# A change to a kernel

A Trainium2 kernel in raw Bass. Each change is traced through the code before it is run; then its result is given, and at the end why.

## The inputs

From the reference program:

~~~python
kernel_name = 'mk_adaln_attn_ffn_d2_seqx_r4_0ed9b6'
~~~

The reference program's inputs, by name, type and shape:

~~~text
x: float32 [4, 512, 512]
fside_BxSxS_0: float32 [4, 512, 512]
cond_512: float32 [4, 128]
L0_cond_w: float32 [512]
L0_cond_u: float32 [512]
L0_attn_Wq: float32 [512, 2048]
L0_attn_Wk: float32 [512, 2048]
L0_attn_Wv: float32 [512, 2048]
L0_attn_Wg: float32 [512, 48]
L0_attn_Wo: float32 [2048, 512]
L0_cond2_w: float32 [512]
L0_cond2_u: float32 [512]
L0_ffn_router_w: float32 [8, 512]
L0_ffn_gate_w: float32 [8, 352, 512]
L0_ffn_up_w: float32 [8, 352, 512]
L0_ffn_down_w: float32 [8, 512, 352]
L1_cond_w: float32 [512]
L1_cond_u: float32 [512]
L1_attn_w_attn: float32 [512, 1536]
L1_attn_b_attn: float32 [1536]
L1_attn_w_proj: float32 [512, 512]
L1_attn_b_proj: float32 [512]
L1_cond2_w: float32 [512]
L1_cond2_u: float32 [512]
L1_ffn_W0: float32 [2048, 512]
L1_ffn_bias0: float32 [2048]
L1_ffn_W1: float32 [512, 2048]
L1_ffn_bias1: float32 [512]
~~~

## The kernel

This version passes the check below. Parts that the changes do not touch are left out, as marked.

~~~python
from contextlib import ExitStack
import numpy as np
import concourse.bass as bass
from concourse import mybir
ALU = mybir.AluOpType
ACT = mybir.ActivationFunctionType
AX = mybir.AxisListType.X
F32 = mybir.dt.float32
F16 = mybir.dt.float16
BF16 = mybir.dt.bfloat16
I32 = mybir.dt.int32
P = 128
B, T, C = 4, 512, 512
CC = C // P
TT = T // P
# ... lines 16 to 26 left out
E, I = 8, 352
KI = (I + P - 1) // P
NT = B * TT
# ... lines 30 to 32 left out
WSCALE = 64.0
class Tally:
    def __init__(self, sem, start=0):
        self.sem, self.n, self.base = sem, start, 0
# ... lines 37 to 47 left out
        self.nc, self.ctx, self.d = nc, ctx, dram
    def sem(self, name):
        return self.nc.alloc_semaphore(name=name)
# ... lines 51 to 53 left out
    nc, ctx = k.nc, k.ctx
    k.ident = ctx.enter_context(nc.sbuf_tensor("ident", [P, P], F32))
    k.ident_b = ctx.enter_context(nc.sbuf_tensor("ident_b", [P, P], BF16))
    k.causal_b = ctx.enter_context(nc.sbuf_tensor("causal_b", [P, P], BF16))
    k.slot = ctx.enter_context(nc.sbuf_tensor("slot", [P, NT], I32))
    k.weight = ctx.enter_context(nc.sbuf_tensor("weight", [P, NT], F32))
# ... lines 60 to 74 left out
    def __init__(self, k, ctx, name, tiles, slots, raws=1, apart=None):
        nc = k.nc
        self.k, self.tiles, self.raws, self.apart = k, tiles, raws, apart
        def sb(n, s):
            return ctx.enter_context(nc.sbuf_tensor(f"{name}_{n}", s, F32))
# ... lines 80 to 87 left out
        self.stored = [k.sem(f"{name}_stored{i}") for i in range(slots)]
        self.loaded = [k.sem(f"{name}_loaded{i}") for i in range(tiles)]
# ... lines 90 to 95 left out
    def act_load(self, act, tile, b, c, units_done):
        src = self.source(b, c)
        if units_done is not None:
            act.wait_ge(self.s["eukv"], units_done)
        act.dma_start(self.kt[tile][:], src).then_inc(self.loaded[tile], 16)
# ... lines 101 to 194 left out
def wkv_setup(k):
    nc, d, ctx = k.nc, k.d, k.ctx
# ... lines 197 to 199 left out
    with ExitStack() as tmp:
        def sb(n, s):
            return tmp.enter_context(nc.sbuf_tensor("ws_" + n, s, F32))
# ... lines 203 to 206 left out
        less, inv = sb("less", [P, B, UNITS]), sb("inv", [P, B, UNITS])
        loaded, act_step, step = k.sem("ws_loaded"), k.sem("ws_act_step"), Tally(k.sem("ws_dve_step"))
        with nc.Block() as block:
            @block.sync
            def _(sp):
                sp.dma_start(wu[:], d["wu"]).then_inc(loaded, 16)
                sp.dma_start(cond[:].rearrange("p b n -> p (b n)"),
                             d["cond"].partition_broadcast(P)).then_inc(loaded, 16)
# ... lines 215 to 248 left out
def layer0_attn(k):
    nc, d = k.nc, k.d
    G = H0 // CC
    with ExitStack() as ctx:
        def sb(n, s, dt=F32):
            return ctx.enter_context(nc.sbuf_tensor("a0_" + n, s, dt))
        zeros = sb("zeros", [P, C])
        wraw = sb("wraw", [P, 3, CC, D0])
        w16 = sb("w16", [P, 2, 2, 3, CC, D0], F16)
# ... lines 258 to 263 left out
        yf = sb("yf", [P, T])
        y16 = sb("y16", [P, 2, CC, T], F16)
        ynext = sb("ynext", [P, 2, CC, T], F16)
        of = sb("of", [P, T])
# ... lines 268 to 292 left out
        ps = [ctx.enter_context(nc.psum_tensor(f"ps0_s{i}", [P, 512], F32)) for i in range(3)]
        psq = [ctx.enter_context(nc.psum_tensor(f"ps0_q{i}", [P, 512], F32)) for i in range(2)]
        psv = ctx.enter_context(nc.psum_tensor("ps0_v", [P, 512], F32))
        pso = ctx.enter_context(nc.psum_tensor("ps0_o", [P, 512], F32))
# ... lines 297 to 331 left out
        kept = nc.dram_tensor("wqkv0_split", [H0 + 1] + list(w16.shape[:1]) + list(w16.shape[2:]), F16)
        def pairs(b, c, i):
            return b * (H0 // 2) + c * (G // 2) + (i // 2 + 1)
        def run(eng, group, last, after_first=lambda: None):
# ... lines 336 to 353 left out
        with nc.Block() as block:
# ... lines 355 to 359 left out
                def keep(h, i):
                    dst = kept[bass.ds(h, 1)].rearrange("a p m k c n -> p (a m) k c n")
                    sp.dma_start(dst, w16[:, i]).then_inc(s[f"w_kept{i}"], 16)
# ... lines 363 to 451 left out
                def y_low(c, n):
                    pool.wait_ge(s["yhi"], n + 1)
                    pool.tensor_tensor(ynew(1, c, n), yf[:], ynew(0, c, n), ALU.subtract).then_inc(s["ylo"], 1)
# ... lines 455 to 477 left out
                        pool.sem_inc(s["y_here"], 16)
# ... lines 479 to 520 left out
                def y_log(n):
                    act.wait_ge(s["x_loaded"], n * 16 + 16)
                    if not (isinstance(n, int) and n == 0):
                        act.wait_ge(s["yf"], n)
                    act.activation(sg[:], xc[:], ACT.Exp, scale=-1.0).then_inc(s["sig_step"], 1)
                    act.wait_ge(s["sig_step"], n + 1)
                    act.activation(sg[:], sg[:], ACT.Ln, bias=1.0).then_inc(s["sig"], 1)
                def y_invert(n):
                    act.wait_ge(s["lsum"], n + 1)
                    act.activation(sg[:], sg[:], ACT.Exp, scale=-1.0).then_inc(s["inv"], 1)
                def y_high(c, n):
                    act.wait_ge(s["yf"], n + 1)
                    act.activation(ynew(0, c, n), yf[:], ACT.Copy).then_inc(s["yhi"], 1)
# ... lines 534 to 728 left out
            def _(dve):
                dve.sem_inc(s["acc"], 1)
                def log_sum(n, u):
                    dve.wait_ge(s["sig"], n + 1)
                    dve.wait_ge(wkv.s["ln"], u + 1)
                    guarded_log(dve, sg[:], wkv.nl[0][:, 1, :], sg[:]).then_inc(s["lsum"], 1)
                def condition(n, b, c):
                    dve.wait_ge(s["inv"], n + 1)
                    if not (isinstance(n, int) and n == 0):
                        dve.wait_ge(s["ylo"], n)
                    conditioned(dve, yf[:], wkv.nl[0][:, 0, :], wkv.constant("fomd", b, c * LAYERS),
                                sg[:]).then_inc(s["yf"], 1)
# ... lines 741 to 814 left out
                def group(b, c, first, output_before):
                    u, u1 = group_units(b, c)
                    bn, it = (b + 1) % B, b * CC + c
                    for i in range(G):
# ... lines 819 to 846 left out
                        if i == 1 and not final(b):
                            log_sum((b + 1) * CC + c, u)
# ... lines 849 to 867 stand in the diff
    with ExitStack() as ctx:
        def sb(n, s, dt=F32):
            return ctx.enter_context(nc.sbuf_tensor("mr_" + n, s, dt))
        wr = sb("wr", [P, CC, E])
        xt = sb("xt", [P, 2, CC, T])
# ... lines 873 to 876 left out
        first = sb("first", [P, E])
# ... lines 878 to 880 left out
        prior = sb("prior", [P, P])
# ... lines 882 to 894 left out
        chosen, upto, over = (after_loads(i * 256, E, NT) for i in range(2, 5))
# ... lines 896 to 903 left out
        x_loaded = [k.sem(f"mr_x_loaded{i}") for i in range(2)]
        nl_loaded = [k.sem(f"mr_nl_loaded{c}") for c in range(CC)]
        with nc.Block() as block:
            @block.sync
            def _(sp):
                sp.dma_start(wr[:], d["router"]).then_inc(s["router"], 16)
                for b in range(B):
                    if b >= 2:
                        sp.wait_ge(s["rows_ps"], (b - 1) * TT)
                    sp.dma_start(xt[:, b % 2], d["x1"][b].rearrange("c p n -> p c n")).then_inc(x_loaded[b % 2], 16)
                    for c in range(CC):
# ... lines 915 to 923 stand in the diff
# ... lines 924 to 991 left out
            def _(dve):
# ... lines 993 to 1042 left out
                dve.tensor_copy(k.slot[:], slotf[:]).then_inc(s["slots"], 1)
                then(dve.tensor_tensor(past, tile_no[:], ends[:].unsqueeze(1).to_broadcast([P, SLOT_TILES, E]),
                                       ALU.is_ge))
# ... lines 1046 to 1052 stand in the diff
            return ctx.enter_context(nc.sbuf_tensor("me_" + n, s, dt))
        xin = sb("xin", [P, 2, C])
        xT = sb("xT", [P, 2, C])
        sg = sb("sg", [P, I])
        gs = sb("gs", [P, I])
# ... lines 1058 to 1063 stand in the diff
        psa = ctx.enter_context(nc.psum_tensor("pse_a", [P, 512], F32))
        psd = ctx.enter_context(nc.psum_tensor("pse_d", [P, 512], F32))
        s = {n: k.sem("me_" + n) for n in (
            "experts", "x0", "x1", "x_ps", "xT", "gate", "up", "sig_step", "sig", "gated", "a", "a_pad", "a_ps", "aT", "down", "y", "stored0",
            "stored1")}
        last = SLOT_TILES - 1
        LAYER = 2
        UNITS = B * CC
# ... lines 1072 to 1077 left out
        with nc.Block() as block:
            @block.sync
            def _(sp):
                def load(j):
                    if j >= 2:
                        sp.wait_ge(s["x_ps"], j - 1)
                    sp.dma_start(xin[:, j % 2, :], d["slot_x"][j * P:(j + 1) * P, :]).then_inc(s[f"x{j % 2}"], 16)
                def store(j):
                    sp.wait_ge(s["y"], j + 1)
# ... lines 1087 to 1092 stand in the diff
                    store(j)
                for i in range(2):
# ... lines 1095 to 1109 stand in the diff
                def turn_x(j):
# ... lines 1111 to 1153 left out
            def _(act):
# ... lines 1155 to 1157 left out
                def sigmoid(j):
# ... lines 1159 to 1165 left out
                    act.activation(sg[:], sg[:], ACT.Exp, scale=-1.0).then_inc(s["sig"], 1)
                def sums(i):
                    u, step = divmod(i, 4)
                    if step == 0 and u + 1 < UNITS:
                        wkv.act_prepare(act, (u + 1) % 2, u + 1, (u + 1) // 2 + 1)
                    if step == 1 and u + 2 < UNITS:
                        wkv.act_load(act, u % 2, (u + 2) // CC, (u + 2) % CC, u + 1)
                    if step == 3:
                        wkv.act_log(act, u, u % 2, *unit(u), u // 2)
# ... lines 1175 to 1180 stand in the diff
                take_x(1)
                for j in range(1, SLOT_TILES):
                    sigmoid(j)
# ... lines 1184 to 1189 stand in the diff
            def _(dve):
# ... lines 1191 to 1221 left out
                for j in range(1, SLOT_TILES):
# ... lines 1223 to 1228 left out
                        mul(j)
# ... lines 1230 to 1340 stand in the diff
        bp = sb("bp", [P, CC])
# ... lines 1342 to 1345 left out
        yf = sb("yf", [P, T])
        y16 = sb("y16", [P, 2, CC, T], F16)
# ... lines 1348 to 1362 left out
        ot16 = sb("ot16", [P, 2, CC, T], F16)
        x3 = sb("x3", [P, CC, T])
# ... lines 1365 to 1372 stand in the diff
        PARTS = ((0, 0), (0, 1), (1, 0))
        wkv = Wkv(k, ctx, "wkv3", 1, 1)
        LAYER = 3
        AHEAD = CC + 1
        UNITS = 2 * CC
# ... lines 1378 to 1385 left out
        def cols(t, j, lo=0, hi=None):
            bank, c0 = score_columns(j)
            hi = P * (j + 1) if hi is None else hi
# ... lines 1389 to 1394 stand in the diff
            @block.sync
            def _(sp):
                def xg(b, c, n):
                    x = d["x2"][bass.ds(b, 1), c].rearrange("a p n -> (a p) n")
                    nl = d["numlog"][2, bass.ds(b, 1), c].rearrange("a p m n -> (a p) m n")
                    if not (isinstance(n, int) and n == CC):
# ... lines 1401 to 1410 stand in the diff
                    sp.wait_ge(s["x3"], b * CC + CC)
                    sp.dma_start(dst, x3[:]).then_inc(s["x3_stored"], 16)
# ... lines 1413 to 1419 left out
                def batch(b, first):
                    for q in range(CC):
                        for kind in range(2):
                            stack(b * CC + q + 1, q + 1, kind)
                        bn, cn = chunk_after(b, q, AHEAD + 1)
# ... lines 1425 to 1445 stand in the diff
                store(B - 1)
                sp.wait_ge(s["x3_stored"], 16 * B)
                sp.wait_ge(s["x_loaded"], 32 * (B * CC + AHEAD + 1 - CC))
                sp.wait_ge(s["stacked"], (B * CC + 1) * 16 * 6)
            @block.gpsimd
            def _(pool):
                def y_low(c, n):
                    pool.wait_ge(s["yhi"], n + 1)
                    y = y_of(n)
                    pool.tensor_tensor(y[:, 1, c, :], yf[:], y[:, 0, c, :], ALU.subtract).then_inc(s["ylo"], 1)
                def v_low(n, q):
                    pool.wait_ge(s["vhi"], n + 1)
                    pool.tensor_tensor(v16[:, q % 2, 1], vf[:], v16[:, q % 2, 0], ALU.subtract).then_inc(s["vlo"], 1)
                def qk_low(n, kind):
# ... lines 1460 to 1473 stand in the diff
                        if q % 2 == 0 and (q or not first):
# ... lines 1475 to 1483 stand in the diff
                            wkv.pool_eukv(pool, 0, unit(b, q)[0])
                batch(0, True)
                with pool.Fori(1, B) as b:
# ... lines 1487 to 1489 left out
            def _(act):
# ... lines 1491 to 1497 stand in the diff
                    act.activation(sg[:, side, :], x, ACT.Exp, scale=-1.0).then_inc(s["sig_step"], 1)
                    act.wait_ge(s["sig_step"], n + 1)
                    act.activation(sg[:, side, :], sg[:, side, :], ACT.Ln, bias=1.0).then_inc(s["sig"], 1)
                def y_invert(n, side):
                    act.wait_ge(s["lsum"], n + 1)
                    act.activation(sg[:, side, :], sg[:, side, :], ACT.Exp, scale=-1.0).then_inc(s["inv"], 1)
                def y_high(c, n):
                    act.wait_ge(s["yf"], n + 1)
                    act.activation(y_of(n)[:, 0, c, :], yf[:], ACT.Copy).then_inc(s["yhi"], 1)
# ... lines 1507 to 1531 left out
                def turned_high(h, i):
                    for bank, width in ((0, 512), (1, 512), (2, 256)):
                        act.wait_ge(s["turned"], h * 3 + bank + 1)
                        act.activation(t16[:, i % 2, 0, bank, 0:width], ps[i % 2][bank][:, 0:width],
                                       ACT.Copy).then_inc(s["thi"], 1)
                act.preload_act_table_set("natural_log_exp_and_others")
# ... lines 1538 to 1553 stand in the diff
                        for i in range(HPC):
                            h = b * H1 + (q * HPC + i)
                            if i == 1 and (q or not first):
# ... lines 1557 to 1568 stand in the diff
                                if q % 2:
                                    wkv.act_load(act, 0, *unit_after(b, q)[1], unit_after(b, q)[0])
# ... lines 1571 to 1581 stand in the diff
                batch(0, True)
# ... lines 1583 to 1588 left out
                act.wait_ge(wkv.stored[0], 16 * UNITS)
# ... lines 1590 to 1607 stand in the diff
                    a, b = ((qkf[0:D1, 0], qkf[0:D1, 1]) if i == 0 else
# ... lines 1609 to 1616 left out
                def turn(h, i):
                    pe.wait_ge(s["expd"], h * TT + TT)
                    for bank, tiles in ((0, (0,)), (1, (1, 3)), (2, (2,))):
                        for m in tiles:
                            _, c0 = turned_columns(m)
# ... lines 1622 to 1624 left out
                        mm.then_inc(s["turned"], 1)
# ... lines 1626 to 1631 stand in the diff
# ... lines 1632 to 1642 left out
                def output(co):
                    for c in range(CC):
                        for n, (op, wpart) in enumerate(PARTS):
# ... lines 1646 to 1653 stand in the diff
                project_v(0, 0)
                scores(0, 0, 0)
                def batch(b, first):
                    for q in range(CC):
                        it = b * CC + q
                        qn = (q + 1) % CC
                        for i in range(HPC):
# ... lines 1661 to 1668 stand in the diff
# ... lines 1669 to 1694 left out
                            if i == 1:
# ... lines 1696 to 1699 left out
                                project_qk(it + 1, qn, 1)
# ... lines 1701 to 1706 stand in the diff
# ... lines 1707 to 1719 left out
            def _(dve):
                def numlog(n):
                    return nl0[:, n] if isinstance(n, int) and n < CC else nlc[:]
                def log_sum(n, side):
                    dve.wait_ge(s["sig"], n + 1)
                    if isinstance(n, int) and n < CC:
                        dve.wait_ge(s["first_nl"], 16)
                    guarded_log(dve, sg[:, side, :], numlog(n)[:, 1, :], sg[:, side, :]).then_inc(s["lsum"], 1)
                def condition(n, side, b, c):
                    dve.wait_ge(s["inv"], n + 1)
                    if not (isinstance(n, int) and n == 0):
                        dve.wait_ge(s["ylo"], n)
                    conditioned(dve, yf[:], numlog(n)[:, 0, :], wkv_at(b, c), sg[:, side, :]).then_inc(s["yf"], 1)
# ... lines 1733 to 1766 left out
                def output(b, co):
                    dve.wait_ge(s["proj"], b * CC + co + 1)
                    if co == 0:
# ... lines 1770 to 1789 stand in the diff
                        for i in range(HPC):
# ... lines 1791 to 1800 left out
                            if last_output:
# ... lines 1802 to 1810 stand in the diff
# ... lines 1811 to 1818 left out
                            if i >= 2 and q % 2:
# ... lines 1820 to 1825 stand in the diff
# ... lines 1826 to 1832 left out
def layer1_ffn(k):
    nc, d = k.nc, k.d
    with ExitStack() as ctx:
        def sb(n, s, dt=F32):
            return ctx.enter_context(nc.sbuf_tensor("f_" + n, s, dt))
        NQ = 4
        HN, CN = F // NQ, C // NQ
# ... lines 1840 to 1842 left out
        w1 = sb("w1", [P, 2, NQ, NF, CN], F16)
        b0 = sb("b0", [P, NF])
        b1 = sb("b1", [P, CC])
        xt = sb("xt", [P, 2, CC, T])
        nl = sb("nl", [P, CC, 2, T])
        yf = sb("yf", [P, CC, T])
# ... lines 1849 to 1859 left out
        UNITS = (B - FIRST) * CC
# ... lines 1861 to 1865 left out
        def split_piece(i, part):
            return w0[:, part, i] if i < NQ else w1[:, part, i - NQ]
# ... lines 1868 to 1908 left out
            def _(pool):
                for u in range(UNITS):
                    wkv.pool_prepare(pool, u, u)
                    if u % CC == 0:
                        pool.wait_ge(s["y"], (FIRST + u // CC) * CC)
                    wkv.join(pool, u, 0, 0)
# ... lines 1915 to 2062 left out
    inv = np.float32(1.0) / np.float32(10000.0) ** (np.arange(half, dtype=np.float32) / np.float32(half))
# ... lines 2064 to 2066 left out
    scale = np.float32(D0 ** -0.5)
# ... lines 2068 to 2077 left out
    down = np.zeros((E, KI * P, C), np.float32)
# ... lines 2079 to 2126 left out
~~~

## The check

Each version is built for the chip and then run in the instruction-level simulator with its race detector on. The run must end, and the outputs must be finite and agree with the reference within bounds. A version can fail by a data race, a semaphore race, a deadlock, NaN or inf, wrong values, a read of memory that it has not written, or a refusal by the build. The simulator fills memory that was never written with NaN and refuses most reads of bytes that still belong to an earlier tile.

## Change 1, to the kernel above

~~~diff
--- before.py
+++ after.py
@@ -849,19 +849,24 @@
                 rope(0, 0)
                 rope(0, 1)
                 run(dve, group, lambda: [output(B * CC - 1, co, B * CC) for co in range(CC)])
+EARLY = 6
+EARLY_PIECES = 6
 class ExpertWeights:
     def __init__(self, k, ctx):
         self.gate_up = ctx.enter_context(k.nc.sbuf_tensor("gate_up", [P, E, 2, CC, I], F32))
         self.down = ctx.enter_context(k.nc.sbuf_tensor("down", [P, E, KI, C], F32))
         self.loaded = [k.sem(f"expert_loaded{e}") for e in range(E)]
+        self.d = k.d
+    def load(self, sp, e):
+        sp.dma_start(self.gate_up[:, e], self.d["gate_up"][:, e]).then_inc(self.loaded[e], 16)
+        sp.dma_start(self.down[:, e], self.d["down"][:, e]).then_inc(self.loaded[e], 16)
 def moe_and_attention(k):
-    with ExitStack() as ctx:
-        w = ExpertWeights(k, ctx)
-        moe_route(k, w)
-        moe_experts(k, w)
-    with ExitStack() as ctx:
-        w = Layer1Weights(k, ctx)
-        moe_combine(k, w)
+    with ExitStack() as outer:
+        with ExitStack() as ctx:
+            experts = ExpertWeights(k, ctx)
+            moe_route(k, experts)
+            w = Layer1Weights(k, outer)
+            moe_experts(k, experts, w)
         layer1_attn(k, w)
 def moe_route(k, w):
     nc, d = k.nc, k.d
@@ -915,9 +920,8 @@
                         if b:
                             sp.wait_ge(s["y"], (b - 1) * CC + c + 1)
                         sp.dma_start(nl[:, c], d["numlog"][1, b, c]).then_inc(nl_loaded[c], 16)
-                for e in range(E):
-                    sp.dma_start(w.gate_up[:, e], d["gate_up"][:, e]).then_inc(w.loaded[e], 16)
-                    sp.dma_start(w.down[:, e], d["down"][:, e]).then_inc(w.loaded[e], 16)
+                for e in range(EARLY):
+                    w.load(sp, e)
             @block.gpsimd
             def _(pool):
                 pool.memset(ones[:], 1.0).then_inc(s["const"], 1)
@@ -1046,7 +1050,7 @@
                 then(dve.tensor_reduce(expertf[:], past, AX, ALU.add))
                 then(dve.tensor_scalar(expertf[:], expertf[:], float(E - 1), None, ALU.min))
                 then(dve.tensor_copy(k.tile_expert[:], expertf[:]))
-def moe_experts(k, w):
+def moe_experts(k, w, w1):
     nc, d = k.nc, k.d
     with ExitStack() as ctx:
         def sb(n, s, dt=F32):
@@ -1058,6 +1062,7 @@
         a = sb("a", [P, 2, KI * P])
         aT = sb("aT", [P, KI * P])
         yo = sb("yo", [P, 2, C])
+        raw = sb("raw", [P, CC, P])
         psx = ctx.enter_context(nc.psum_tensor("pse_x", [P, 512], F32))
         psg = ctx.enter_context(nc.psum_tensor("pse_g", [P, 512], F32))
         psu = ctx.enter_context(nc.psum_tensor("pse_u", [P, 512], F32))
@@ -1087,6 +1092,8 @@
                     sp.dma_start(d["slot_y"][j * P:(j + 1) * P, :], yo[:, j % 2, :]).then_inc(s[f"stored{j % 2}"], 16)
                 load(0)
                 load(1)
+                for e in range(EARLY, E):
+                    w.load(sp, e)
                 for j in range(SLOT_TILES):
                     if j + 2 <= SLOT_TILES:
                         load(j + 2)
@@ -1095,15 +1102,21 @@
                     sp.wait_ge(s[f"stored{i}"], 16 * ((SLOT_TILES + 1 - i) // 2))
             @block.gpsimd
             def _(pool):
-                for e in range(E):
+                def ready(e):
                     pool.wait_ge(w.loaded[e], 32)
                     pool.sem_inc(s["experts"], 1)
+                for e in range(EARLY):
+                    ready(e)
                 wkv.pool_ekv(pool, 0, 0)
+                for e in range(EARLY, E):
+                    ready(e)
                 for u in range(UNITS):
                     wkv.pool_eukv(pool, u % 2, u)
                     if u + 1 < UNITS:
                         wkv.pool_ekv(pool, (u + 1) % 2, u + 1)
                     wkv.join(pool, u, u % 2, u // 2)
+                    if u % 2 and u // 2 < EARLY_PIECES:
+                        w1.pool_low(pool, raw, u // 2)
             @block.tensor
             def _(pe):
                 pe.wait_ge(s["a_pad"], 1)
@@ -1175,6 +1188,7 @@
                         wkv.act_store(act, u, u % 2, LAYER, u // CC, u % CC)
                 for tile in range(2):
                     wkv.act_load(act, tile, 0, tile, None)
+                w1.act_load(act, raw, 0)
                 take_x(0)
                 wkv.act_prepare(act, 0, 0, 1)
                 sigmoid(0)
@@ -1184,6 +1198,11 @@
                     take_x(j + 1)
                     for i in scans(j):
                         sums(i)
+                    p, step = divmod(j - 2, 3)
+                    if step == 0 and p < EARLY_PIECES:
+                        w1.act_split(act, raw, p)
+                    if step == 2 and p + 1 < EARLY_PIECES:
+                        w1.act_load(act, raw, p + 1)
                 for slot in range(2):
                     act.wait_ge(wkv.stored[slot], 16 * (UNITS // 2))
             @block.vector
@@ -1230,111 +1249,44 @@
                     out(j - 1)
                 take_a(last)
                 out(last)
-def moe_combine(k, w):
-    nc, d = k.nc, k.d
-    with ExitStack() as ctx:
-        def sb(n, s, dt=F32):
-            return ctx.enter_context(nc.sbuf_tensor("mc_" + n, s, dt))
-        got = sb("got", [P, NT, C])
-        yw = sb("yw", [P, 2, C])
-        xt = sb("xt", [P, 2, CC, T])
-        ps = [ctx.enter_context(nc.psum_tensor(f"psc_{i}", [P, 512], F32)) for i in range(2)]
-        s = {n: k.sem("mc_" + n) for n in ("x0", "x1", "weighted", "turned", "x2", "stored")}
-        gathered = [k.sem(f"mc_gathered{b}") for b in range(B)]
-        with nc.Block() as block:
-            @block.gpsimd
-            def _(pool):
-                for i in range(NT):
-                    pool.indirect_dma_start(got[:, i, :], None, d["slot_y"],
-                                            bass.IndirectOffsetOnAxis(ap=k.slot[:, i:i + 1], axis=0)
-                                            ).then_inc(gathered[i // TT], 16)
-                w.pool_split(pool)
-            @block.scalar
-            def _(act):
-                w.act_split(act)
-            @block.sync
-            def _(sp):
-                for b in range(B):
-                    if b >= 2:
-                        sp.wait_ge(s["stored"], 16 * (b - 1))
-                    sp.dma_start(xt[:, b % 2], d["x1"][b].rearrange("c p n -> p c n")).then_inc(s[f"x{b % 2}"], 16)
-                    if b >= 1:
-                        sp.wait_ge(s["x2"], TT * b)
-                        sp.dma_start(d["x2"][b - 1].rearrange("c p n -> p c n"), xt[:, (b - 1) % 2]).then_inc(s["stored"], 16)
-                sp.wait_ge(s["x2"], TT * B)
-                sp.dma_start(d["x2"][B - 1].rearrange("c p n -> p c n"), xt[:, (B - 1) % 2]).then_inc(s["stored"], 16)
-                sp.wait_ge(s["stored"], 16 * B)
-            @block.tensor
-            def _(pe):
-                for i in range(NT):
-                    pe.wait_ge(s["weighted"], i + 1)
-                    if i >= 2:
-                        pe.wait_ge(s["x2"], i - 1)
-                    for c in range(CC):
-                        mm = pe.transpose(ps[i % 2][:, c * P:(c + 1) * P], yw[:, i % 2, c * P:(c + 1) * P], k.ident[:])
-                    mm.then_inc(s["turned"], 1)
-            @block.vector
-            def _(dve):
-                def weigh(i):
-                    dve.wait_ge(gathered[i // TT], 16 * TT)
-                    if i >= 2:
-                        dve.wait_ge(s["turned"], i - 1)
-                    dve.tensor_scalar(yw[:, i % 2, :], got[:, i, :], k.weight[:, i:i + 1], None,
-                                      ALU.mult).then_inc(s["weighted"], 1)
-                weigh(0)
-                for i in range(NT):
-                    if i + 1 < NT:
-                        weigh(i + 1)
-                    b, t = divmod(i, TT)
-                    if t == 0:
-                        dve.wait_ge(s[f"x{b % 2}"], 16 * (b // 2 + 1))
-                    dve.wait_ge(s["turned"], i + 1)
-                    x = xt[:, b % 2, :, t * P:(t + 1) * P]
-                    dve.tensor_tensor(x, ps[i % 2][:].rearrange("p (c n) -> p c n", c=CC), x, ALU.add).then_inc(s["x2"], 1)
 class Layer1Weights:
+    KINDS = 3
     def __init__(self, k, ctx):
-        def sb(n, s, dt=F32):
-            return ctx.enter_context(k.nc.sbuf_tensor("w1_" + n, s, dt))
         self.k = k
-        self.raw = sb("raw", [P, 2, 3, CC, P])
-        self.w16 = sb("w16", [P, 2, CC, 3, CC, P], F16)
-        self.wp = sb("wp", [P, CC, C])
-        self.wp16 = sb("wp16", [P, 2, CC, C], F16)
-        self.s = {n: k.sem("w1_" + n) for n in ("raw0", "raw1", "w64", "whi", "wlo")}
-    def act_split(self, act):
-        s, d = self.s, self.k.d
-        def load(n):
-            if n < CC:
-                if n >= 2:
-                    act.wait_ge(s["wlo"], n - 1)
-                act.dma_start(self.raw[:, n % 2], d["wqkv1"][n]).then_inc(s[f"raw{n % 2}"], 16)
-        act.dma_start(self.wp[:], d["wp1"]).then_inc(s["raw0"], 16)
-        load(0)
-        load(1)
-        for n in range(CC):
-            act.wait_ge(s[f"raw{n % 2}"], (n // 2 + 1 + (n % 2 == 0)) * 16)
-            src = self.raw[:, n % 2]
-            act.activation(src, src, ACT.Copy, scale=WSCALE).then_inc(s["w64"], 1)
-            act.wait_ge(s["w64"], n + 1)
-            act.activation(self.w16[:, 0, n], src, ACT.Copy).then_inc(s["whi"], 1)
-            load(n + 2)
-        act.activation(self.wp[:], self.wp[:], ACT.Copy, scale=WSCALE).then_inc(s["w64"], 1)
-        act.wait_ge(s["w64"], CC + 1)
-        act.activation(self.wp16[:, 0], self.wp[:], ACT.Copy).then_inc(s["whi"], 1)
-    def pool_split(self, pool):
-        s = self.s
-        for n in range(CC):
-            pool.wait_ge(s["whi"], n + 1)
-            pool.tensor_tensor(self.w16[:, 1, n], self.raw[:, n % 2], self.w16[:, 0, n],
-                               ALU.subtract).then_inc(s["wlo"], 1)
-        pool.wait_ge(s["whi"], CC + 1)
-        pool.tensor_tensor(self.wp16[:, 1], self.wp[:], self.wp16[:, 0], ALU.subtract).then_inc(s["wlo"], 1)
+        self.w16 = []
+        self.s = {n: k.sem("w1_" + n) for n in ("raw", "w64", "whi", "wlo")}
+        for n in range(CC // 2):
+            self.add(ctx, n, "right")
+    def add(self, ctx, n, side):
+        self.w16.append(ctx.enter_context(
+            self.k.nc.sbuf_tensor(f"w1_w16_{n}", [P, 2, self.KINDS, CC, P], F16, side=side)))
+    def part(self, p, part):
+        return self.w16[p // self.KINDS][:, part, p % self.KINDS]
+    def act_load(self, act, raw, p):
+        if p:
+            act.wait_ge(self.s["wlo"], p)
+        act.dma_start(raw[:], self.k.d["wqkv1"][p // self.KINDS][:, p % self.KINDS]).then_inc(self.s["raw"], 16)
+    def act_split(self, act, raw, p):
+        act.wait_ge(self.s["raw"], p * 16 + 16)
+        act.activation(raw[:], raw[:], ACT.Copy, scale=WSCALE).then_inc(self.s["w64"], 1)
+        act.wait_ge(self.s["w64"], p + 1)
+        act.activation(self.part(p, 0), raw[:], ACT.Copy).then_inc(self.s["whi"], 1)
+    def pool_low(self, pool, raw, p):
+        pool.wait_ge(self.s["whi"], p + 1)
+        pool.tensor_tensor(self.part(p, 1), raw[:], self.part(p, 0), ALU.subtract).then_inc(self.s["wlo"], 1)
 def layer1_attn(k, w):
     nc, d = k.nc, k.d
     with ExitStack() as ctx:
         def sb(n, s, dt=F32):
             return ctx.enter_context(nc.sbuf_tensor("a1_" + n, s, dt))
-        w16, wp16 = w.w16, w.wp16
+        for n in range(CC // 2, CC):
+            w.add(ctx, n, "left")
+        w16 = w.w16
+        wp16 = sb("wp16", [P, 2, CC, C], F16)
+        raw = sb("raw", [P, CC, P])
+        wp_raw = raw[:].rearrange("p c n -> p (c n)")
+        got = sb("got", [P, 2 * TT, C])
+        xm = sb("xm", [P, CC, T])
         bqk = sb("bqk", [P, 3, CC])
         bq = sb("bq", [P, CC])
         bv = sb("bv", [P, C])
@@ -1365,8 +1317,10 @@
         ps = [[ctx.enter_context(nc.psum_tensor(f"ps1_{a}{i}", [P, 512], F32)) for i in range(3)] for a in range(2)]
         pso = ctx.enter_context(nc.psum_tensor("ps1_o", [P, 512], F32))
         psp = ctx.enter_context(nc.psum_tensor("ps1_p", [P, 512], F32))
+        gathered = [k.sem(f"a1_gathered{b}") for b in range(B)]
         s = {n: k.sem("a1_" + n) for n in (
-            "fixed", "biased", "first_x", "first_nl", "x_loaded", "sig_step", "sig", "lsum", "inv", "yf", "yhi", "ylo", "y_here",
+            "x1_first", "x1_here", "weighted", "moved", "x2", "x2_stored", "wp_raw", "wp64", "wp_hi", "wp_lo",
+            "fixed", "biased", "first_nl", "x_loaded", "sig_step", "sig", "lsum", "inv", "yf", "yhi", "ylo", "y_here",
             "bq", "qproj", "q", "q_hi", "kproj", "k", "k_hi", "qk_low", "parts_out", "stacked", "vproj", "vf", "vhi", "vlo", "scores", "nmax", "expd",
             "turned", "thi", "tlo", "pv", "rsum", "o", "ot_ps", "ot_hi", "ot_lo", "proj", "x3", "x3_loaded", "x3_stored")}
         SCALE = float(np.float32(1.0) / np.sqrt(np.float32(D1)))
@@ -1389,6 +1343,14 @@
             return t[bank][:, c0 + lo:c0 + hi] if isinstance(t, list) else t[:, bank, c0 + lo:c0 + hi]
         def chunk_after(b, q, n):
             return (b + (q + n) // CC) % B, (q + n) % CC
+        def pieces(q):
+            first = EARLY_PIECES + 3 * q
+            return range(first, min(first + 3, CC * w.KINDS + CC))
+        def bank_of(i):
+            return ps[1][i % 2] if i < 2 * TT else pso
+        def x2_tile(i):
+            b, t = divmod(i, TT)
+            return (xm if b else x3)[:, :, t * P:(t + 1) * P]
         def y_of(n):
             return y16 if isinstance(n, int) and n < CC else ynext
         with nc.Block() as block:
@@ -1401,10 +1363,16 @@
                         sp.wait_ge(s["yf"], n)
                     sp.dma_start(xc[:], x).then_inc(s["x_loaded"], 16)
                     sp.dma_start(nlc[:], nl).then_inc(s["x_loaded"], 16)
+                def keep(b):
+                    sp.wait_ge(s["x2"], b * TT + TT)
+                    sp.dma_start(d["x2"][b].rearrange("c p n -> p c n"), (xm if b else x3)[:]).then_inc(s["x2_stored"], 16)
+                def take_x1(b):
+                    if b >= 2:
+                        sp.wait_ge(s["x2_stored"], b * 16)
+                    sp.dma_start(xm[:], d["x1"][b].rearrange("c p n -> p c n")).then_inc(s["x1_here"], 16)
                 def residual(b):
                     x = d["x2"][bass.ds(b, 1)].rearrange("a c p n -> p (a c) n")
-                    if not isinstance(b, int):
-                        sp.wait_ge(s["x3_stored"], b * 16)
+                    sp.wait_ge(s["x3_stored"], b * 16)
                     sp.dma_start(x3[:], x).then_inc(s["x3_loaded"], 16)
                 def store(b):
                     dst = d["x3"][bass.ds(b, 1)].rearrange("a c p n -> p (a c) n")
@@ -1425,21 +1393,30 @@
                         xg(bn, cn, b * CC + q + (AHEAD + 1))
                         if q == 0 and not first:
                             store(b - 1)
-                        if q == 1:
+                        if first and q < 2:
+                            keep(q + 2)
+                            if q == 0:
+                                take_x1(3)
+                        if q == 1 and not first:
                             residual(b)
                         if q == 2:
                             sp.wait_ge(s["vproj"], b * CC + CC)
                             sp.wait_ge(s["ylo"], b * CC + 2 * CC)
                             sp.dma_start(y16[:], ynext[:]).then_inc(s["y_here"], 16)
-                sp.dma_start(x3[:], d["x2"][0].rearrange("c p n -> p c n")).then_inc(s["first_x"], 16)
+                sp.dma_start(x3[:], d["x1"][0].rearrange("c p n -> p c n")).then_inc(s["x1_first"], 16)
+                take_x1(1)
                 sp.dma_start(nl0[:], d["numlog"][2, 0].rearrange("c p m n -> p c m n")).then_inc(s["first_nl"], 16)
                 sp.dma_start(bqk[:], d["bqkv1"]).then_inc(s["fixed"], 16)
                 sp.dma_start(bv[:], d["bv1"].partition_broadcast(P)).then_inc(s["fixed"], 16)
                 sp.dma_start(bp[:], d["bp1"]).then_inc(s["fixed"], 16)
+                keep(0)
+                keep(1)
+                sp.wait_ge(s["x2_stored"], 32)
                 xg(1, 0, CC)
-                xg(1, 1, CC + 1)
+                take_x1(2)
                 for kind in range(2):
                     stack(0, 0, kind)
+                xg(1, 1, CC + 1)
                 batch(0, True)
                 with sp.Fori(1, B) as b:
                     batch(b, False)
@@ -1460,14 +1437,31 @@
                     pool.wait_ge(s["k_hi" if kind else "q_hi"], n + 1)
                     pool.tensor_tensor(qk16[:, kind, 1], qkf[:, kind], qk16[:, kind, 0],
                                        ALU.subtract).then_inc(s["qk_low"], 1)
+                def gather(i):
+                    if i >= 2 * TT:
+                        pool.wait_ge(s["moved"], i - 2 * TT + 1)
+                    pool.indirect_dma_start(got[:, i % (2 * TT), :], None, d["slot_y"],
+                                            bass.IndirectOffsetOnAxis(ap=k.slot[:, i:i + 1], axis=0)
+                                            ).then_inc(gathered[i // TT], 16)
+                def wp_low(c):
+                    pool.wait_ge(s["wp_hi"], c + 1)
+                    pool.tensor_tensor(wp16[:, 1, c], wp_raw, wp16[:, 0, c], ALU.subtract).then_inc(s["wp_lo"], 1)
+                def low_piece(p):
+                    if p < CC * w.KINDS:
+                        w.pool_low(pool, raw, p)
+                    else:
+                        wp_low(p - CC * w.KINDS)
+                for i in range(2 * TT):
+                    gather(i)
                 for n in range(CC):
                     y_low(n, n)
+                    gather(2 * TT + n)
                 pool.wait_ge(s["ylo"], CC)
                 pool.sem_inc(s["y_here"], 16)
-                y_low(0, CC)
                 qk_low(0, 0)
                 qk_low(0, 1)
                 v_low(0, 0)
+                y_low(0, CC)
                 def batch(b, first):
                     for q in range(CC):
                         it = b * CC + q
@@ -1475,9 +1469,15 @@
                             before = unit_before(b, q)[0]
                             wkv.join(pool, before, 0, before)
                         qk_low(it + 1, 0)
+                        if first and q == 0:
+                            for i in range(3 * TT, 4 * TT):
+                                gather(i)
                         if q % 2 == 0:
                             wkv.pool_ekv(pool, 0, unit(b, q)[0])
                         qk_low(it + 1, 1)
+                        if first:
+                            for p in pieces(q):
+                                low_piece(p)
                         y_low(chunk_after(0, q, AHEAD)[1], it + AHEAD)
                         v_low(it + 1, q + 1)
                         if q % 2 == 0:
@@ -1491,7 +1491,7 @@
                 def y_log(n, side):
                     if isinstance(n, int) and n < CC:
                         x = x3[:, n, :]
-                        act.wait_ge(s["first_x"], 16)
+                        act.wait_ge(s["x2"], TT)
                     else:
                         x = xc[:]
                         act.wait_ge(s["x_loaded"], n * 32 - 32 * (CC - 1))
@@ -1538,16 +1538,38 @@
                 wkv.act_load(act, 0, 0, 0, None)
                 y_log(0, 0)
                 wkv.act_prepare(act, 0, 0, 1)
-                for n in range(CC + 1):
-                    if n < CC:
+                def load_piece(p):
+                    if p < CC * w.KINDS:
+                        w.act_load(act, raw, p)
+                    elif p < CC * w.KINDS + CC:
+                        c = p - CC * w.KINDS
+                        act.wait_ge(w.s["wlo"], CC * w.KINDS)
+                        if c:
+                            act.wait_ge(s["wp_lo"], c)
+                        act.dma_start(wp_raw, d["wp1"][:, c]).then_inc(s["wp_raw"], 16)
+                def split_piece(p):
+                    if p < CC * w.KINDS:
+                        w.act_split(act, raw, p)
+                    else:
+                        c = p - CC * w.KINDS
+                        act.wait_ge(s["wp_raw"], c * 16 + 16)
+                        act.activation(wp_raw, wp_raw, ACT.Copy, scale=WSCALE).then_inc(s["wp64"], 1)
+                        act.wait_ge(s["wp64"], c + 1)
+                        act.activation(wp16[:, 0, c], wp_raw, ACT.Copy).then_inc(s["wp_hi"], 1)
+                for n in range(CC):
+                    if n + 1 < CC:
                         y_log(n + 1, (n + 1) % 2)
                     y_invert(n, n % 2)
-                    y_high(n % CC, n)
+                    y_high(n, n)
+                load_piece(EARLY_PIECES)
                 act.wait_ge(s["bq"], 1)
                 take_q(0, 0)
                 take_k(0, 0)
                 v_high(0, 0)
+                y_log(CC, 0)
                 exps(0, 0)
+                y_invert(CC, 0)
+                y_high(0, CC)
                 def batch(b, first):
                     for q in range(CC):
                         it = b * CC + q
@@ -1557,12 +1579,17 @@
                                 ot_high(it - 1, (q - 1) % CC)
                             turned_high(h, i)
                             exps(h + 1, i + 1)
+                            late = first and q == 0
                             if i == 0:
-                                y_log(it + AHEAD, (q + AHEAD) % 2)
+                                if not late:
+                                    y_log(it + AHEAD, (q + AHEAD) % 2)
                                 take_q(it + 1, (q + 1) % CC)
                             if i == 1:
                                 take_k(it + 1, (q + 1) % CC)
-                                y_invert(it + AHEAD, (q + AHEAD) % 2)
+                                if late:
+                                    y_log(it + AHEAD, (q + AHEAD) % 2)
+                                else:
+                                    y_invert(it + AHEAD, (q + AHEAD) % 2)
                                 if q % 2 == 0 and (q or not first):
                                     before, (ub, uc) = unit_before(b, q)
                                     wkv.act_log(act, before, 0, ub, column(uc), before)
@@ -1571,11 +1598,20 @@
                             if i == 2:
                                 if q == CC - 1:
                                     act.wait_ge(s["y_here"], b * 16 + 32)
-                                y_high((q + AHEAD) % CC, it + AHEAD)
+                                if late:
+                                    y_invert(it + AHEAD, (q + AHEAD) % 2)
+                                else:
+                                    y_high((q + AHEAD) % CC, it + AHEAD)
                                 v_high(it + 1, q + 1)
                                 if q % 2 == 0 and (q or not first):
                                     before, (ub, uc) = unit_before(b, q)
                                     wkv.act_store(act, before, 0, LAYER, ub, uc)
+                            if i == 3 and late:
+                                y_high(AHEAD % CC, AHEAD)
+                            if first and i < len(pieces(q)):
+                                split_piece(pieces(q)[i])
+                            if first and i and i - 1 < len(pieces(q)):
+                                load_piece(pieces(q)[i - 1] + 1)
                             if i == 3 and q % 2:
                                 after = unit_after(b, q)[0]
                                 wkv.act_prepare(act, 0, after, after + 1)
@@ -1590,18 +1626,33 @@
                 act.wait_ge(wkv.loaded[0], 16 * (UNITS + 1))
             @block.tensor
             def _(pe):
+                def move(i):
+                    pe.wait_ge(s["weighted"], i + 1)
+                    if i >= 2 * TT:
+                        pe.wait_ge(s["o"], i - 2 * TT)
+                    elif i >= 2:
+                        pe.wait_ge(s["x2"], i - 1)
+                    for c in range(CC):
+                        mm = pe.transpose(bank_of(i)[:, c * P:(c + 1) * P], got[:, i % (2 * TT), c * P:(c + 1) * P], k.ident[:])
+                    mm.then_inc(s["moved"], 1)
                 def project_qk(n, q, kind):
+                    if isinstance(n, int) and CC // 2 <= n < CC:
+                        pe.wait_ge(w.s["wlo"], n * w.KINDS + kind + 1)
                     for c in range(CC):
+                        if isinstance(n, int) and n + kind == 0:
+                            pe.wait_ge(s["ylo"], c + 1)
                         for m, (yp, wpart) in enumerate(PARTS):
-                            mm = pe.matmul(psp[:], w16[:, wpart, q, kind, c, :], y16[:, yp, c, :],
+                            mm = pe.matmul(psp[:], w16[q][:, wpart, kind, c, :], y16[:, yp, c, :],
                                            start=c + m == 0, stop=c == CC - 1 and m == 2)
                     mm.then_inc(s["kproj" if kind else "qproj"], 1)
                 def project_v(n, q):
+                    if isinstance(n, int) and CC // 2 <= n < CC:
+                        pe.wait_ge(w.s["wlo"], n * w.KINDS + 3)
                     for t in range(TT):
                         for c in range(CC):
                             for m, (yp, wpart) in enumerate(PARTS):
                                 mm = pe.matmul(psp[:, t * P:(t + 1) * P], y16[:, yp, c, t * P:(t + 1) * P],
-                                               w16[:, wpart, q, 2, c, :], start=c + m == 0,
+                                               w16[q][:, wpart, 2, c, :], start=c + m == 0,
                                                stop=c == CC - 1 and m == 2)
                     mm.then_inc(s["vproj"], 1)
                 def scores(h, q, i):
@@ -1626,6 +1677,8 @@
                 def values(h, q, i):
                     if not (isinstance(h, int) and h == 0):
                         pe.wait_ge(s["o"], h)
+                    if isinstance(h, int) and h < 2 * TT:
+                        pe.wait_ge(s["x2"], 2 * TT + h + 1)
                     for j in range(TT):
                         for m in range(j + 1):
                             bank, c0 = turned_columns(m)
@@ -1646,8 +1699,10 @@
                             mm = pe.matmul(psp[:], wp16[:, wpart, c, co * P:(co + 1) * P], ot16[:, op, c, :],
                                            start=c + n == 0, stop=c == CC - 1 and n == 2)
                     mm.then_inc(s["proj"], 1)
+                for i in range(2 * TT):
+                    move(i)
+                project_qk(0, 0, 0)
                 pe.wait_ge(s["y_here"], 16)
-                project_qk(0, 0, 0)
                 pe.wait_ge(s["q"], 1)
                 project_qk(0, 0, 1)
                 pe.wait_ge(s["k"], 1)
@@ -1661,8 +1716,11 @@
                             h = b * H1 + (q * HPC + i)
                             last_output = i == 3 and q == 0 and not first
                             if last_output:
+                                pe.wait_ge(s["wp_lo"], CC)
                                 pe.wait_ge(s["vf"], it + 2)
                                 output(0)
+                            if first and h == 0:
+                                pe.wait_ge(s["x2"], 2 * TT)
                             pe.wait_ge(s["tlo"], h * 3)
                             if i < HPC - 1:
                                 if i == 0:
@@ -1701,6 +1759,8 @@
                             if i == 2:
                                 pe.wait_ge(s["k"], it + 2)
                                 project_v(it + 1, qn)
+                            if first and h < 2 * TT:
+                                move(2 * TT + h)
                             if last_output:
                                 pe.wait_ge(s["x3"], (b - 1) * CC + 3)
                                 output(3)
@@ -1770,20 +1830,46 @@
                         dve.wait_ge(s["biased"], b * 2 + 2)
                     dve.scalar_tensor_tensor(out=x3[:, co, :], in0=psp[:], scalar=1.0 / WSCALE,
                                              in1=x3[:, co, :], op0=ALU.mult, op1=ALU.add).then_inc(s["x3"], 1)
+                def weigh(i):
+                    dve.wait_ge(gathered[i // TT], 16 * TT)
+                    dve.tensor_scalar(got[:, i % (2 * TT), :], got[:, i % (2 * TT), :], k.weight[:, i:i + 1], None,
+                                      ALU.mult).then_inc(s["weighted"], 1)
+                def add_moved(i):
+                    dve.wait_ge(s["moved"], i + 1)
+                    if i % TT == 0:
+                        if i < TT:
+                            dve.wait_ge(s["x1_first"], 16)
+                        else:
+                            dve.wait_ge(s["x1_here"], 16 * (i // TT))
+                    x = x2_tile(i)
+                    dve.tensor_tensor(x, bank_of(i)[:].rearrange("p (c n) -> p c n", c=CC), x, ALU.add).then_inc(s["x2"], 1)
                 def add_bias(b, first):
-                    dve.wait_ge(s["x3_loaded"], b * 16 + 16)
+                    if isinstance(b, int):
+                        dve.wait_ge(s["x2"], TT)
+                        dve.wait_ge(s["x2_stored"], 16)
+                    else:
+                        dve.wait_ge(s["x3_loaded"], b * 16)
                     for co in range(first, first + 2):
                         i = dve.tensor_scalar(x3[:, co, :], x3[:, co, :], bp[:, co:co + 1], None, ALU.add)
                     i.then_inc(s["biased"], 1)
-                log_sum(0, 0)
-                for n in range(CC + 1):
-                    if n < CC:
-                        log_sum(n + 1, (n + 1) % 2)
-                    condition(n, n % 2, n // CC, n % CC)
                 dve.wait_ge(s["fixed"], 48)
                 dve.tensor_scalar(bq[:], bqk[:, 0, :], SCALE, None, ALU.mult).then_inc(s["bq"], 1)
+                weigh(0)
+                for i in range(TT):
+                    weigh(i + 1)
+                    add_moved(i)
+                log_sum(0, 0)
+                for n in range(CC):
+                    if n + 1 < CC:
+                        log_sum(n + 1, (n + 1) % 2)
+                    if TT + n + 1 < 2 * TT:
+                        weigh(TT + n + 1)
+                    add_moved(TT + n)
+                    condition(n, n % 2, 0, n)
                 take_v(0, 0)
+                log_sum(CC, 0)
                 maxima(0, 0)
+                condition(CC, 0, 1, 0)
                 def batch(b, first):
                     for q in range(CC):
                         it = b * CC + q
@@ -1802,9 +1888,10 @@
                                 output(b - 1, 2)
                             if i or q or not first:
                                 out(h - 1, q if i else q + 1, (i - 1) % HPC)
-                            if i == 0:
+                            late = first and q == 0
+                            if i == late:
                                 log_sum(it + AHEAD, (q + AHEAD) % 2)
-                            if i == 1:
+                            if i == 1 + late:
                                 condition(it + AHEAD, (q + AHEAD) % 2, *chunk_after(b, q, AHEAD))
                             u, (ub, uc) = unit(b, q)
                             if i == 1 and q % 2 == 0:
@@ -1820,6 +1907,9 @@
                                 wkv.dve_backward(dve, u, ub, column(uc), i - 2)
                             if last_output:
                                 output(b - 1, 3)
+                            if first and h < 2 * TT:
+                                weigh(2 * TT + h)
+                                add_moved(2 * TT + h)
                             if i == 3:
                                 if q >= 2:
                                     add_bias(b, (q - 2) * 2)
~~~

### Trace

1. Hunks in order.
- `ExpertWeights.load` plus `EARLY = 6`: expert loads are split 6 + 2 between the route and experts blocks, with `loaded[e]` unchanged. `moe_combine` is removed.
- `moe_experts` gains `raw` [P, CC, P] F32. Pool gets `ready(e)` and `w1.pool_low`; ACT gets `w1.act_load` and `w1.act_split`.
- `Layer1Weights` becomes per-chunk `w16[n]` tiles on chosen sides, with semaphores `raw`, `w64`, `whi`, `wlo`.
- `layer1_attn` gains `wp16`, `raw`, `got`, `xm`, and helpers `pieces`, `bank_of`, `x2_tile`.
- SP gets `keep`, `take_x1` and a changed `residual`. Pool gets `gather`, `wp_low`, `low_piece`. ACT gets `load_piece`, `split_piece` and a late chunk 5. PE gets `move` and extra waits. DVE gets `weigh`, `add_moved` and a changed `add_bias`.

2. Expert loads. `load` issues two DMAs, each adding 16 to `loaded[e]`, and `ready` waits for 32. Experts 6 and 7 are issued by SP without a wait after `load(0)` and `load(1)`. Pool reaches `ready(6)` after `pool_ekv(pool, 0, 0)`, which ACT's `act_prepare(act, 0, 0, 1)` precedes `sigmoid(0)` to feed. Every expert is loaded once.

3. Pieces in the experts block. Can `raw` be overwritten early? `act_load` for p > 0 waits `wlo >= p`, and the low subtraction of p-1 increments it, so no. Load 0 is issued before the loop. `divmod(j - 2, 3)` gives split(0) at j=2, load(1) at j=4, split(1) at j=5, load(5) at j=16 and split(5) at j=17. Each load precedes its split here. Pool's `pool_low(0)` comes at u=1 and `pool_low(4)` at u=9. The bodies of `scans` and `join` are left out, so the exact pace cannot be confirmed, but the order load, split, low is sound. Load 6 is not issued here, because `p + 1 < EARLY_PIECES` stops at 5. At the end of the block `raw` stands at 6 * 16 = 96.

4. Layer 1 gather path. `gather(i)` for i >= 8 waits `moved >= i - 7`, so `move(i-8)` has read `got[:, i % 8]`. `weigh` multiplies in place after `gathered[i // TT] >= 64`, and each batch has its own semaphore. `move(i)` for 2 <= i < 8 waits `x2 >= i - 1`, so `add_moved(i-2)` has emptied `ps[1][i % 2]`. For h=0, `pe.wait_ge(s["x2"], 8)` guards the later use of `ps[1]`. These orders hold in the printed lines.

5. `pso` sharing. `move(8 + h)` waits `o >= h`, and `values(h)` waits `x2 >= 9 + h`. If `values(h)` were called before `move(8 + h)` there would be a cycle. The call is in left-out lines; DVE's `out(h - 1, ...)` in trip h points to `values(h - 1)` being there too, which would be consistent. No finding rests on this.

6. ACT prologue of layer 1. The loop runs `y_log(n + 1)` (only if `n + 1 < CC`), `y_invert(n)`, `y_high(n)` for n = 0..3, then `load_piece(EARLY_PIECES)`. That is `w.act_load(act, raw, 6)`, waiting `wlo >= 6`, which the experts block supplied. `raw` now heads to 7 * 16 = 112. Then come `take_q`, `take_k`, `v_high`, `y_log(CC, 0)`, `exps`, `y_invert`, `y_high`. SP issues `xg(1, 0, CC)` after x2_stored 32, so `y_log(CC, 0)` has its data.

7. ACT batch 0, q=0. `pieces(0)` is range(6, 9) = 6, 7, 8. The added lines stand in this order: `if first and i < len(pieces(q)): split_piece(pieces(q)[i])`, then `if first and i and i - 1 < len(pieces(q)): load_piece(pieces(q)[i - 1] + 1)`.
- i=0: `split_piece(6)` waits `raw >= 6*16+16 = 112`, which load 6 meets. The load condition is false because i is 0.
- i=1: `split_piece(7)` runs first. `act.wait_ge(self.s["raw"], p * 16 + 16)` asks for 128. The load for this trip, `load_piece(pieces(0)[0] + 1)` = load 7, stands after it on the same engine.

8. Could load 7 have been issued elsewhere? Increments of `w.s["raw"]` come only from `act_load`. Its calls are p=0 before the experts loop, p=1..5 in that loop, and `load_piece`. `load_piece` is called once with 6 before the batch and otherwise only in the line above. SP and Pool never load a piece. Left-out lines predate the new methods, so none can call them. Seven loads give at most 112, and 128 cannot arrive before ACT passes its own wait.

9. Does anything else release it? ACT's instructions are taken in program order, so load 7 never issues. Pool finishes `low_piece(6)` and stops in `low_piece(7)` at `whi >= 8`. DVE then stops for want of `turned_high(2, 2)`, and PE and SP stop behind DVE. The wait is static and independent of timing.

10. Remaining places. `keep(3)` writes `d["x2"][3]` and raises `x2_stored` to 64. The waits on it are SP 32, `take_x1` at 32 and 48, and `add_bias` at 16. None asks for 64, yet `xg` reads x2[3] in batch 1 at q=2 and `residual(3)` reads it later. The Trainium skill's DMA page says that two DMAs on one queue are not ordered and that the completion semaphore is the order. That is a second suspicion, but those reads come after the point where ACT is stuck, and `keep(3)` itself needs `x2 >= 16` in q=1.

11. Is x2[2] covered? The first read is at batch 0, q=2, after `take_x1(3)` waited 48, so yes. `add_bias(0, ...)` waits only 16 while two stores share the semaphore, but DVE has already waited `x1_here >= 32`, which follows SP's wait of 32.

12. Space. Each `w16` chunk takes 2*3*4*128*2 = 6144 bytes per partition. The full totals cannot be formed from the printed lines.

13. Weighing. ACT waits for `raw >= 128` in head i=1 of the first chunk while the only DMA that could raise it is queued behind that wait. This holds on every schedule and is met before the possible DRAM race on x2[3]. The forecast is a deadlock in layer 1 attention.

Verdict before the run: it deadlocks (chance of passing: 3 in 100).

### Result

The version failed with a data race.

~~~text
RaceCondition: Single-core race (core 0)
WRITE(me_raw) without proper synchronization with prior op WRITE(me_raw) that updates w1_raw to 16, but this WRITE only waited on w1_raw >= 0 since its last clear or decrement (64 increments before that are not counted). Both are SDMA packets (numbered per (queue, engine) ring, over the whole run, in the order their producers registered them): prior is packets on HWDGE queue of Activation (qActDynamicHW) engines 0,1,2,3,4,5,6,7,8,9,10,11,12,13,14,15 (#52 on engine 0); current is packets on HWDGE queue of Activation (qActDynamicHW) engines 0,1,2,3,4,5,6,7,8,9,10,11,12,13,14,15 (#54 on engine 0) [cut]
Prior Instruction I-13708 : ACT DMACopy out=[dt.float32@me_raw_set:[[512, 128], [1, 512]]] in=[dt.float32@in_wqkv1_set:[[1536, 128], [1, 512]]] queue=qActDynamicHW mode=Copy oob_is_err=True cce_op=AluOpType.bypass single_packet=False ant_dge_precooked=True  update:S[w1_raw]+=16
Current Instruction I-13734 : ACT DMACopy out=[dt.float32@me_raw_set:[[512, 128], [1, 512]]] in=[dt.float32@in_wqkv1_set:[[1536, 128], [1, 512]]] queue=qActDynamicHW mode=Copy oob_is_err=True cce_op=AluOpType.bypass single_packet=False ant_dge_precooked=True  update:S[w1_raw]+=16
~~~

## Trying a fix

The message names two writes of `me_raw` by ACT loads; the first brings `w1_raw` to 16, and the second has waited only for `w1_raw >= 0`. In the experts loop `j` starts at 1, and `divmod(-1, 3)` is (-1, 2). So `step == 2` and `p + 1 < EARLY_PIECES` hold, and `act_load` runs with piece 0 again, before split 0 and without its `wlo` wait. The added load needs `p >= 0`. The extra 16 also hid the deadlock of step 7: with it, split 7 finds 128. Load 7 must stand before split 7 in its trip; a trip earlier it would wait for Pool's `low_piece(6)` too soon. Step 10's store of x2[3] gets a wait for 64. The wait for 16 in `add_bias` counts one of two stores in flight, so it too takes 64.

~~~diff
--- before.py
+++ after.py
@@ -1202,5 +1202,5 @@
                     if step == 0 and p < EARLY_PIECES:
                         w1.act_split(act, raw, p)
-                    if step == 2 and p + 1 < EARLY_PIECES:
+                    if step == 2 and 0 <= p < EARLY_PIECES - 1:
                         w1.act_load(act, raw, p + 1)
                 for slot in range(2):
@@ -1398,4 +1398,6 @@
                             if q == 0:
                                 take_x1(3)
+                            else:
+                                sp.wait_ge(s["x2_stored"], 64)
                         if q == 1 and not first:
                             residual(b)
@@ -1609,8 +1611,8 @@
                             if i == 3 and late:
                                 y_high(AHEAD % CC, AHEAD)
+                            if first and i and i - 1 < len(pieces(q)):
+                                load_piece(pieces(q)[i - 1] + 1)
                             if first and i < len(pieces(q)):
                                 split_piece(pieces(q)[i])
-                            if first and i and i - 1 < len(pieces(q)):
-                                load_piece(pieces(q)[i - 1] + 1)
                             if i == 3 and q % 2:
                                 after = unit_after(b, q)[0]
@@ -1847,5 +1849,5 @@
                     if isinstance(b, int):
                         dve.wait_ge(s["x2"], TT)
-                        dve.wait_ge(s["x2_stored"], 16)
+                        dve.wait_ge(s["x2_stored"], 64)
                     else:
                         dve.wait_ge(s["x3_loaded"], b * 16)
~~~

Six loads now leave `w1_raw` at 96, and each later load waits for the previous low part. In layer 1, load 6 gives 112 and load 7 gives 128 before split 7 asks for it. Load 7 waits for Pool, whose `qk_low(1, 1)` needs only the earlier `take_k`. The waits for 64 follow `keep(3)` in batch 0, before DVE reaches `add_bias` at q=2. The risk is a cycle through left-out lines, or another hidden fault. Chance of passing: 77 in 100.

The patched version deadlocked.

~~~text
DeadlockException: Deadlock detected!
simulate(): machine quiescent with 16 timeline(s) still parked — deadlock:
  Core 0: ACT waits for PL, PL waits for ACT.
  The program has branches, so an instruction said to be still to come may never run.
  Core 0: ACT is stuck at I-13982 (DMACopy, kernel.py:100): wkv2_eukv (Sem161) is 10 and must be >= 11. PL I-11085 (TensorTensor, kernel.py:122) would add 1, but comes 1 instruction after I-11083, where PL is stuck; 5 more instructions would add to it.
  Core 0: PL is stuck at I-11083 (TensorTensor, kernel.py:1276): w1_whi (Sem137)
~~~

### A second try, on top of the first

The first fault is gone; the cured schedule shows a cycle in the experts block that the duplicate load may have kept from being reached. ACT waits for `wkv2_eukv` at 11, which is `act_load(..., u + 1)` in `sums(41)`, u=10. Pool's `pool_eukv` of unit 10 comes after the low part at u=9, piece 4, which waits for `w1_whi`. The tail is cut, so the count 5 comes from the code. ACT gives it in split 4, after all of `scans(14)`. At a likely three sums a tile, `sums(41)` is the last of tile 14. In general the wait at i = 8p + 9 must follow split p, but 9p + 6 sums precede it, too many from p=4. Splitting before the tile's sums leaves 9p + 3, enough through p=5. Moving Pool's low part later would delay the `wlo` that the next load needs.

~~~diff
--- before.py
+++ after.py
@@ -1197,9 +1197,9 @@
                     sigmoid(j)
                     take_x(j + 1)
-                    for i in scans(j):
-                        sums(i)
                     p, step = divmod(j - 2, 3)
                     if step == 0 and p < EARLY_PIECES:
                         w1.act_split(act, raw, p)
+                    for i in scans(j):
+                        sums(i)
                     if step == 2 and 0 <= p < EARLY_PIECES - 1:
                         w1.act_load(act, raw, p + 1)
~~~

Split 4 now precedes `sums(41)`, and split 5 at j=17 follows about 48 sums, before `sums(49)`. A split waits only for its own load, issued a tile earlier, so it adds no wait on Pool. Loads stay after the sums, where Pool can reach the preceding low part. The pace of `scans` is inferred, and for piece 5 the margin is one sum. Layer 1 has not yet been reached by a run, so its waits remain the main risk. Chance of passing: 72 in 100.

The patched version passed the check.

The passing run confirms that the experts block and layer 1 end without the race or the cycle; the patched version was not run on a chip. It cures the fault and keeps the change. The second try's three sums a tile rest on left-out `scans`. At `add_bias` the two stores are not "in flight": DVE has already waited for `x1_here` at 32, which follows SP's wait for 32. That raise to 64 is added order, and neither wait for 64 was tested alone.

## Why change 1 failed

The rule comes from the message and the settled order of DMA packets: within one ring a later write is not ordered after an earlier write, so two DMAs on ACT's queue into the same bytes need a wait from which the first one's completion follows. Before the change, `load(n)` was called once per chunk in `Layer1Weights.act_split`, and from the third load on it waited for `wlo`, so no slot of `raw` was written twice without a wait.

The second fault has its own rule: an engine must not stop in a wait whose increment another engine gives only after a wait of its own, if the first engine supplies that second wait only later in its program. Before the change Pool's loop of `pool_eukv`, `pool_ekv` and `join` waited for no weight split.

A chip could be harmed (not run). The repeat can overwrite bytes already scaled. `act_split` of piece 1 asks for 32, which the two copies of load 0 supply without load 1.

The trace in hindsight. Step 3 went wrong. It evaluated `divmod(j - 2, 3)` from j = 2, although the loop starts at 1, and the load condition has no lower bound on p. It also called the order load, split, low sound while leaving the pace open, and the pace is what closed the second cycle.

At the end of the experts block the total would be 7 * 16 = 112, not 96. After `load_piece(EARLY_PIECES)` it is 128, not step 6's 112, so in the failing version `split_piece(7)` does not wait for load 7, and step 7's wait for 112 can be met before load 6 has landed. Step 8's list of calls misses the one with piece 0 in trip j = 1: there are eight loads up to that point, not seven. The deadlock of step 13's forecast therefore does not follow at split 7, nor does the stop of ACT there on which steps 9 and 10 rest. The cycle that the second run met stands earlier, in the experts block, and does not depend on the count of `w1_raw`. If layer 1 were reached, piece 7 could be split from piece 6's bytes, while Pool may still read `raw` (not run). With the duplicate gone the argument of steps 7 to 9 holds for layer 1, so the order of split and load was a real fault. No run showed it, because the first patch cured it together with the duplicate.

Step 10's suspicion, that no printed wait asks `x2_stored` for 64, was answered by an added wait. Some of the kernel's lines are left out.

To carry over. When a software-pipelined schedule derives a piece and step with `divmod(j - offset, n)`, evaluate the loop's first trip below the offset, count every DMA increment from the actual calls before trusting a later wait value, and compare the pace of both engines that wait on each other.
